# A change to a kernel

A Trainium2 kernel in raw Bass. Each change is traced through the code before it is run; then its result is given, and at the end why.

## The inputs

From the reference program:

~~~python
kernel_name = 'mk_pixart_resid_d4_seqx_r8_c10e00'
~~~

The reference program's inputs, by name, type and shape:

~~~text
x: float32 [64, 64, 128]
ctx_1024: float32 [64, 64, 128]
condB_tau: float32 [64]
fside_BxS2_0: float32 [64, 64]
condB_pt: float32 [64]
_lenS2: int32 [64]
L0_xcond_Wq: float32 [128, 128]
L0_xcond_bq: float32 [128]
L0_xcond_Wk: float32 [128, 128]
L0_xcond_bk: float32 [128]
L0_xcond_Wv: float32 [128, 128]
L0_xcond_bv: float32 [128]
L0_xcond_Wo: float32 [128, 128]
L0_xcond_bo: float32 [128]
L0_ffn_g_info: float32 [12, 2, 128]
L0_ffn_W_qkv: float32 [128, 384]
L0_ffn_W_proj: float32 [128, 128]
L0_ffn_b_proj: float32 [128]
L1_xcond_Wq: float32 [128, 128]
L1_xcond_bq: float32 [128]
L1_xcond_Wk: float32 [128, 128]
L1_xcond_bk: float32 [128]
L1_xcond_Wv: float32 [128, 128]
L1_xcond_bv: float32 [128]
L1_xcond_Wo: float32 [128, 128]
L1_xcond_bo: float32 [128]
L1_ffn_Wg: float32 [128, 8]
L1_ffn_We: float32 [128, 128]
L1_ffn_be: float32 [128]
L2_xcond_W_a: float32 [128, 128]
L2_xcond_W_c: float32 [128, 256]
L2_ffn_gate_w: float32 [128, 8]
L2_ffn_sh_gate: float32 [128, 256]
L2_ffn_sh_up: float32 [128, 256]
L2_ffn_sh_down: float32 [256, 128]
L2_ffn_rt_gate: float32 [8, 128, 256]
L2_ffn_rt_up: float32 [8, 128, 256]
L2_ffn_rt_down: float32 [8, 256, 128]
L3_xcond_Wq: float32 [128, 128]
L3_xcond_bq: float32 [128]
L3_xcond_Wk: float32 [128, 128]
L3_xcond_bk: float32 [128]
L3_xcond_Wv: float32 [128, 128]
L3_xcond_bv: float32 [128]
L3_xcond_Wo: float32 [128, 128]
L3_xcond_bo: float32 [128]
L3_ffn_Wr: float32 [8, 128]
L3_ffn_br: float32 [8]
L3_ffn_W1: float32 [8, 512, 128]
L3_ffn_b1: float32 [8, 512]
L3_ffn_W2: float32 [8, 128, 512]
L3_ffn_b2: float32 [8, 128]
~~~

## The kernel

This version passes the check below. Parts that the changes do not touch are left out, as marked.

~~~python
from contextlib import ExitStack
import numpy as np
import concourse.bass as bass
from concourse import mybir
from concourse.alu_op_type import AluOpType as ALU
ACT = mybir.ActivationFunctionType
AX = mybir.AxisListType
F32 = mybir.dt.float32
BF16 = mybir.dt.bfloat16
I32 = mybir.dt.int32
U32 = mybir.dt.uint32
B, S, D = 64, 64, 128
H, E = 16, 8
G = H // 2
TOK = B * S
TILES = TOK // 128
CHUNK = 512
# ... lines 18 to 22 left out
NE = 8
CAP = TOK // NE
WINDOW, DEV_POW = 16.0, 128.0
BIG = float(2 ** 60)
SLOTS = -(-(TOK // 128 + 8 - 1) // 4) * 4
TWO_ONES = float(np.array([0x3F803F80], np.uint32).view(np.float32)[0])
UNIT = 4
UNITS = B // UNIT
RG = 4
# ... lines 32 to 38 stand in the diff
for _n, _w in CST:
    CST_AT[_n] = CST_COLS
    CST_COLS += _w
def constants():
    p = np.arange(128)
# ... lines 44 to 46 left out
    parts = {
        "ident": np.eye(128),
        "v_mask": key_copy[:, None] == lane_copy[None, 0:16],
        "add_left": (add_row < 6) & (add_row // 3 == add_col),
        "head4": head[:, None] % HPR == np.arange(HPR)[None, :],
        "heads_pad": np.concatenate([np.zeros((128, 16)), head[:, None] == np.arange(H)[None, :], np.zeros((128, 16))], axis=1),
        "heads_rep": head[:, None] == p[None, :] % H,
        "mean_h": (p[:, None] // H == np.arange(CHUNKS)[None, :]) * (-0.5 / H),
        "first_w": NE - np.arange(NE)[None, :] + 0 * p[:, None],
# ... lines 56 to 63 stand in the diff
        "slot_no": np.arange(SLOTS)[None, :] + 0 * p[:, None],
        "row_no": 128 * (SLOTS + np.arange(TILES))[None, :] + p[:, None],
        "spare_row": 128 * np.arange(SLOTS)[None, :] + p[:, None],
    }
    return np.concatenate([parts[n] for n, _ in CST], axis=1).astype(np.float32)
def wait_reuse(eng, semaphore, value):
    if not isinstance(value, int) or value > 0:
        eng.wait_ge(semaphore, value)
def pipeline(eng, count, period, lag, step):
    first = -(-max(lag + 1, period) // period)
    for k in range(first * period):
        step(k, k // period, k % period, lambda l, k=k: k - l >= 0)
    with eng.Fori(first, count // period) as turn:
# ... lines 77 to 83 left out
def build(nc, a, out):
    ctx = ExitStack()
    with ctx:
        def sb(name, shape, dt=F32):
            return ctx.enter_context(nc.sbuf_tensor(name, shape, dt))
# ... lines 89 to 92 left out
        X = sb("X", [128, TILES, D])
        ctxT = sb("ctxT", [128, TOK])
        QT = sb("QT", [128, TILES * (D + 2)])
        ROW = [D + 2, D + 1]
# ... lines 97 to 102 left out
        def const(name, rows=128):
            return cst[0:rows, CST_AT[name]:CST_AT[name] + dict(CST)[name]]
        ident = const("ident")
        v_mask = const("v_mask")
        head4 = const("head4")
        heads_pad = const("heads_pad")
        heads_rep = const("heads_rep")
        mean_h = const("mean_h")
        first_w = const("first_w")
# ... lines 112 to 119 stand in the diff
        slot_no = const("slot_no")
        row_no = const("row_no")
        spare_row = const("spare_row")
        gcol = sb("gcol", [128, 2])
# ... lines 124 to 127 left out
        REG_ROWS = HPR * REG
# ... lines 129 to 150 left out
        rt = sb("rt", [128, 4, NE, TILES])
# ... lines 152 to 157 left out
        logit = sb("logit", [128, NE, TILES])
        oh = sb("oh", [128, NE, TILES])
# ... lines 160 to 165 left out
        xl = [work[1][:, 2 * CHUNK + TPC * (D + 2) * i:2 * CHUNK + TPC * (D + 2) * (i + 1)] for i in range(2)]
# ... lines 167 to 172 left out
        gate = sb("gate", [128, 4, TILES])
        guide_pad = gate[:, :, :].rearrange("p j t -> p (j t)")[:, 0:3 * H]
        ones128 = sb("ones128", [128, 128])
# ... lines 176 to 189 left out
        rw = sb("rw", [128, 2, NE])
        rb = sb("rb", [128, NE])
# ... lines 192 to 197 left out
        slot_row = sb("slot_row", [128, SLOTS], I32)
# ... lines 199 to 203 left out
        by_row = lambda x, m: x[:, 0:TPC * ROW[m]].rearrange("p (t d) -> p t d", d=ROW[m])
# ... lines 205 to 211 left out
        XS_ROWS = NE * TOK + (SLOTS - TILES) * 128
        xs_dram = [nc.dram_tensor(f"xs_dram{m}", [XS_ROWS, ROW[m]], F32).ap() for m in range(2)]
        ys_dram = nc.dram_tensor("ys_dram", [SLOTS * 128 + TOK, D], F32).ap()
        ps_sc = pb("ps_sc", RG)
        ps_pt = pb("ps_pt", 2)
        psT = pb("psT", 1)
# ... lines 218 to 220 left out
        last_xT = [ctxT[:, 2560 + 512 * i:3072 + 512 * i] for i in range(3)]
        psS = [ps_sc[:, 512 * i:512 * i + 512] for i in range(2)]
        psP = [ps_sc[:, 1024 + 512 * i:1536 + 512 * i] for i in range(2)]
        psO = [ps_pt[:, 512 * i:512 * i + 512] for i in range(2)]
# ... lines 225 to 275 left out
        route_pe = sem("route_pe")
        logit_half = sem("logit_half")
        logit_ready = sem("logit_ready")
# ... lines 279 to 309 left out
        group_step = sem("group_step")
        group_scan = sem("group_scan")
        group_rank = sem("group_rank")
        placed = sem("placed")
        counted = sem("counted")
# ... lines 315 to 320 stand in the diff
        group_norm = sem("group_norm")
        row_norm = sem("row_norm")
        row_norm_v = sem("row_norm_v")
        pair_turned = sem("pair_turned")
        pair_xT = sem("pair_xT")
        pair_logits = sem("pair_logits")
        logits_kept = sem("logits_kept")
        experts_loaded = sem("experts_loaded")
        tiles_loaded = [sem(f"tiles_loaded{i}") for i in range(2)]
# ... lines 330 to 348 left out
        e_y = sem("e_y")
        b2_loaded = sem("b2_loaded")
        ones_again = sem("ones_again")
# ... lines 352 to 361 stand in the diff
        g_loaded = sem("g_loaded")
        sim_step = sem("sim_step")
        sim_pe = sem("sim_pe")
# ... lines 365 to 388 left out
        SHARED_LN = [2, 3, 4, 5, 6]
        MOE = [(5, 256, SLOTS, 0), (7, 512, SLOTS, SLOTS)]
# ... lines 391 to 396 left out
        def _(sp):
            sp.dma_start(ctxT[:, 0:1024], a["ctxT"][:, 0:1024]).then_inc(ctx_first, 16)
            sp.dma_start(cst[:, :], a["cst"]).then_inc(cst_loaded, 16)
            sp.dma_start(tau_b[:, :], a["condB_tau"].rearrange("(o b) -> o b", o=1).broadcast_to([128, B])).then_inc(side_loaded, 16)
# ... lines 401 to 408 left out
            sp.dma_start(bo[:, :, :].rearrange("p l d -> p (l d)"), a["bo"].broadcast_to([128, 4 * D])).then_inc(w_loaded, 16)
            for l in range(1, 4):
                sp.dma_start(W[l][:, :, :], a["W"][l].rearrange("j d e -> d j e")).then_inc(w_loaded, 16)
            for q in range(4):
                sp.dma_start(X[:, 8 * q:8 * q + 8, :], xv[:, 8 * q:8 * q + 8, :]).then_inc(x_loaded, 16)
            sp.dma_start(w1f[:, 0:NE], a["L1_ffn_Wg"]).then_inc(w1f_loaded, 16)
            sp.dma_start(w1f[:, NE:NE + D], a["L1_ffn_We"]).then_inc(w1f_loaded, 16)
            sp.dma_start(be[:, :], a["L1_ffn_be"].broadcast_to([128, D])).then_inc(w1f_loaded, 16)
# ... lines 417 to 419 left out
            for h in range(2):
                sp.dma_start(gcols[64 * h:64 * h + 64, 0, :], a["pt2"][h:h + 1, :].broadcast_to([64, TILES])).then_inc(l2_loaded, 16)
            sp.dma_start(rw[:, 0, :], a["L2_ffn_gate_w"]).then_inc(mw_loaded, 16)
            sp.dma_start(rw[:, 1, :], a["L3_ffn_WrT"]).then_inc(mw_loaded, 16)
            sp.dma_start(rb[:, :], a["L3_ffn_br"].broadcast_to([128, NE])).then_inc(mw_loaded, 16)
            def zero_rows(m):
# ... lines 426 to 428 left out
                sp.dma_start(xs_dram[m].rearrange("(t p r) d -> p t (r d)", p=128, r=2),
                             zeros.unsqueeze(1).broadcast_to([128, n, 2 * ROW[m]])).then_inc(zeroed, 16)
            wmaskb_by_tile = [wmaskb[32 * j:32 * j + 32, :] for j in range(2)]
            sp.wait_ge(delta_split, 5)
            for r in range(RG):
                for h in range(2):
                    for j in range(3):
                        at = 32 * r + 3 * h + j
# ... lines 437 to 456 left out
            def mixture(m):
                ln, F, tiles, before = MOE[m]
# ... lines 459 to 473 left out
                else:
# ... lines 475 to 479 left out
                    for e in range(NE):
                        at = NE * n + 512 * e
                        sp.wait_ge(pv_ready, units_before[3] + -(-(at + 512) // vb_unit))
                        sp.dma_start(wv[:, at:at + 512].rearrange("p (j d) -> p j d", j=4),
                                     a["L3_ffn_W2T"][e].rearrange("(j p) d -> p j d", p=128)).then_inc(experts_loaded, 16)
                    sp.wait_ge(staged, 2 * units_before[4])
                    sp.dma_start(b2_all, a["L3_ffn_b2"].broadcast_to([128, NE * D])).then_inc(b2_loaded, 16)
                sp.wait_ge(place_step, PLACE_STEPS[m + 1])
                rows = [sp.alloc_register(f"row{m}{i}") for i in range(4)]
# ... lines 489 to 502 stand in the diff
                for q in range(4):
                    sp.dma_start(QT[:, 0:TOK].rearrange("p (t d) -> p t d", d=D)[:, 8 * q:8 * q + 8, :],
                                 ys_rows[:, 8 * q:8 * q + 8, :]).then_inc(rows_back[q], 16)
# ... lines 506 to 508 left out
            for q in range(4):
                sp.wait_ge(x_updated, TILES * 7 + 8 * q + 8)
                sp.dma_start(ov[:, 8 * q:8 * q + 8, :], X[:, 8 * q:8 * q + 8, :]).then_inc(stored, 16)
            sp.wait_ge(stored, 64)
        @block.gpsimd
        def _(pool):
            pool.memset(ones128[:, :], 1.0).then_inc(consts_ready, 1)
# ... lines 516 to 518 left out
            pool.tensor_copy(add_l[:, :], const("add_left")).then_inc(consts_ready, 1)
            pool.wait_ge(half_ready, 1)
            for i in range(2):
                rows = slice(64 * i, 64 * i + 64)
                pool.wait_ge(consts_ready, 2 + 2 * i)
                pool.memset(v_groups[rows, :, 1 - i, :], 0.0).then_inc(consts_ready, 1)
                pool.memset(v_groups[rows, :, i, E], 1.0).then_inc(consts_ready, 1)
            pool.wait_ge(consts_ready, 6)
            def attention(l):
                wb = units_before[l]
                pool.wait_ge(w_loaded, W_DMAS * 16)
                def stage(u):
# ... lines 531 to 533 left out
                    for h in range(2):
                        at = (u * UNIT + 2 * h) * S
                        pool.tensor_tensor(
                            by_head[:, 2 * h:2 * h + 2, :, :],
                            KT[:, at:at + 2 * S].rearrange("p (b k) -> p b k", k=S).unsqueeze(2).broadcast_to([128, 2, HPR, S]),
                            head4.unsqueeze(1).unsqueeze(3).broadcast_to([128, 2, HPR, S]), ALU.mult).then_inc(staged, 1)
                def add_bias(u):
                    t = 2 * u
                    pool.tensor_tensor(X[:, t:t + 2, :], X[:, t:t + 2, :], bo[:, l, :].unsqueeze(1).broadcast_to([128, 2, D]),
# ... lines 543 to 548 left out
                add_bias(1)
                for u in range(2, UNITS):
                    stage(u)
# ... lines 552 to 561 stand in the diff
                        pool.wait_ge(scored, q + 1)
# ... lines 563 to 573 stand in the diff
                    pool.wait_ge(q_ready, CHUNKS + c + 1)
                    q = QT[:, CHUNK * c:CHUNK * c + CHUNK]
                    pool.tensor_tensor(sq[c], q, q, ALU.mult).then_inc(squared, 1)
# ... lines 577 to 583 left out
                pool.partition_all_reduce(ext[:, 2:4], ext[:, 0:2], CHUNKS, bass.bass_isa.ReduceOp.max).then_inc(sim_pool, 2)
# ... lines 585 to 610 left out
            def mixture(m):
                ln, F, tiles, before = MOE[m]
                if m == 0:
                    pool.wait_ge(x_updated, TILES * 4)
# ... lines 615 to 622 stand in the diff
                    pool.wait_ge(e_y, before + k + 1)
                    pool.sem_inc(slot_free, 1)
                    pool.indirect_dma_start(ys_dram[:, :], bass.IndirectOffsetOnAxis(to_row[u // 4][:, u % 4:u % 4 + 1], 0),
                                            ys[u // 4][:, 128 * (u % 4):128 * (u % 4) + 128], None).then_inc(rows_out[u // 4], 16)
                pipeline(pool, tiles, 8, 0, put_back)
# ... lines 628 to 630 left out
            for i in range(2):
                rows = slice(64 * i, 64 * i + 64)
                if i == 1:
                    pool.wait_ge(ones_again, 2)
                pool.memset(v_groups[rows, :, 1 - i, :], 0.0).then_inc(ones_again, 1)
                pool.memset(v_groups[rows, :, i, E], 1.0).then_inc(ones_again, 1)
# ... lines 637 to 640 left out
        def _(v):
# ... lines 642 to 645 left out
            def split3(x, parts, counter, n):
                v.tensor_copy(parts[:, 0, :], x[:, 1, :]).then_inc(counter, 1)
                v.wait_ge(counter, n + 1)
                v.tensor_tensor(x[:, 2, :], x[:, 1, :], parts[:, 0, :], ALU.subtract).then_inc(counter, 1)
# ... lines 650 to 652 left out
                v.tensor_tensor(x[:, 1, :], x[:, 2, :], parts[:, 1, :], ALU.subtract).then_inc(counter, 1)
# ... lines 654 to 657 left out
            def windows():
# ... lines 659 to 665 left out
                v.tensor_scalar(wmask[:, 0, :], idx_row[0:64, :], winb[:, 2:3], -BIG, ALU.is_lt, ALU.mult).then_inc(win_step, 1)
                v.wait_ge(win_step, 5)
                v.tensor_scalar(wmask[:, 1, :], idx_row[0:64, :], winb[:, 3:4], -BIG, ALU.is_gt, ALU.mult).then_inc(win_step, 1)
                v.wait_ge(win_step, 6)
                v.tensor_tensor(wmaskb[:, :], wmask[:, 0, :], wmask[:, 1, :], ALU.min).then_inc(win_step, 1)
                v.tensor_scalar(gcols[:, 1, :], gcols[:, 0, :], idx_col, None, ALU.subtract).then_inc(gcol_step, 1)
# ... lines 672 to 677 left out
            def tile_stats(ln, t):
# ... lines 679 to 682 left out
                v.bn_stats(stats[:, bass.ds(t, 1), :].rearrange("p o c -> p (o c)"),
                           X[:, bass.ds(t, 1), :].rearrange("p o d -> p (o d)")).then_inc(stats_ready, 1)
# ... lines 685 to 705 left out
            def newton(ts, counter, n, done, j):
# ... lines 707 to 713 left out
                v.scalar_tensor_tensor(nmr[:, ts], lnw[:, 0, ts], -0.5, rstd[:, ts], ALU.mult, ALU.mult).then_inc(done, 1)
            def normalise_half(ln, k, u):
# ... lines 716 to 718 left out
                for j in range(TPC // 2, TPC):
                    t = k * TPC + j
                    v.tensor_scalar(xn[u][:, j, :], X[:, bass.ds(t, 1), :].rearrange("p o d -> p (o d)"),
                                    rstd[:, bass.ds(t, 1)], nmr[:, bass.ds(t, 1)], ALU.mult, ALU.add).then_inc(xn_half, 1)
            def take_values(l, c, slot):
                v.wait_ge(v_proj, CHUNKS * l + c + 1)
                v.tensor_copy(v_groups[0:64, bass.ds(c * CHUNKS * G, CHUNKS * G), 0, 0:E],
                              psO[slot][0:64, :].rearrange("p (g d) -> p g d", d=E)).then_inc(v_ready, 1)
# ... lines 727 to 735 left out
            def prepare(l, ln, tau):
                def step(k, turn, u, live):
                    if live(0):
                        normalise_half(ln, k, u)
                    if live(1):
                        s = (u + 1) % 2
                        v.wait_ge(xt_in_psum, CHUNKS * ln + k)
                        v.tensor_copy(xts[s][:, :], (psT, psY)[s][:, :]).then_inc(xt_ready, 1)
# ... lines 744 to 755 left out
            def attention(l):
                wb = units_before[l]
                masked = l == 1
                def scores(u):
# ... lines 760 to 763 left out
                    for t in range(2):
                        v.tensor_reduce(mx4[:, :, HPR * t:HPR * t + HPR], sc[:, :, HPR * t:HPR * t + HPR], AX.X,
# ... lines 766 to 771 left out
                    for t in range(2):
                        g = slice(HPR * t, HPR * t + HPR)
                        v.wait_ge(max_ready, 2 * n + t + 1)
                        v.tensor_tensor(pr[:, t], sc[:, :, g], mx4[:, :, g].unsqueeze(3).broadcast_to([128, RG, HPR, S]),
                                        ALU.subtract).then_inc(shifted, 1)
                def values(u):
# ... lines 778 to 787 stand in the diff
                    v.tensor_tensor(o_rows[:, :].rearrange("p (g d) -> p g d", d=E), o[:, :, 0:E],
                                    rden[:, :].unsqueeze(2).broadcast_to([128, 2 * H, E]), ALU.mult).then_inc(ots_ready, 1)
                def mix_registers(u):
# ... lines 791 to 808 left out
                for u in range(UNITS + 3):
                    if u < UNITS:
# ... lines 811 to 813 left out
                    elif l == 0 and u == UNITS:
                        windows()
                        guides()
                    elif masked and u < UNITS + 2:
                        mix_registers(u - 2)
                    if l == 3 and u == UNITS:
# ... lines 820 to 885 stand in the diff
                v.wait_ge(group_norm, 16)
# ... lines 887 to 896 stand in the diff
                v.wait_ge(zeroed, 32)
                def rows(k):
                    for t in range(k * TPC + TPC // 2, k * TPC + TPC):
                        v.tensor_scalar(rows_of_x[0][:, t, 0:D], X[:, t, :], rstd[:, t:t + 1], nmr[:, t:t + 1],
                                        ALU.mult, ALU.add).then_inc(xn_half, 1)
                v.wait_ge(norm_ready, 2 * 5 + 2)
                rows(0)
                rows(1)
                for k in range(2 * GROUPS + 2):
# ... lines 906 to 912 stand in the diff
                        v.wait_ge(score_act, q + 1)
                        ts = slice(8 * q, 8 * q + 8)
                        v.tensor_scalar(rows_of_x[0][:, ts, D + 1], gate[:, 2, ts], 0.5, 0.5, ALU.mult, ALU.add).then_inc(scored, 1)
                        place(0, q)
                    if k + 2 < CHUNKS:
                        rows(k + 2)
# ... lines 919 to 922 left out
            def shared_hidden(c):
                for j in range(2):
# ... lines 925 to 927 left out
                    v.tensor_tensor(sh_h[c % 2][j][:, :], sc2[j][:, :], psP[j][:, :], ALU.mult).then_inc(sh_hid, 1)
            def shared_add(c):
                v.wait_ge(sh_out, c + 1)
                xc = X[:, c * TPC:c * TPC + TPC, :].rearrange("p t d -> p (t d)")
                v.tensor_tensor(xc, psO[0][:, :], xc, ALU.add).then_inc(sh_added, 1)
            def classes():
# ... lines 934 to 951 left out
                v.tensor_reduce(ext[:, 0:1], sim, AX.XY, ALU.max).then_inc(sim_step, 1)
                v.tensor_reduce(ext[:, 1:2], sim, AX.XY, ALU.min, negate=True).then_inc(sim_step, 1)
# ... lines 954 to 956 left out
                v.tensor_scalar(simr, psT[0:CHUNKS, :], ext[:, 3:4], ext[:, 4:5], ALU.add, ALU.is_gt).then_inc(sim_step, 1)
# ... lines 958 to 964 left out
                v.tensor_tensor(clsb[:, 5, :], clsb[:, 1, :], clsb[:, 0, :], ALU.subtract).then_inc(neg_ready, 1)
# ... lines 966 to 1024 left out
            def routing():
                n = 0
                by_tile = lambda x: x.rearrange("p e t -> p t e")
# ... lines 1028 to 1046 left out
                flat = lambda j: rt[:, j, :, :].rearrange("p e t -> p (e t)")
# ... lines 1048 to 1119 left out
            def mixture(m):
                ln, F, tiles, before = MOE[m]
# ... lines 1122 to 1221 left out
        def _(act):
# ... lines 1223 to 1228 left out
            def normalise(ln, k, u):
                wait_reuse(act, xt_in_psum, CHUNKS * ln + k - 1)
                tiles = TPC // 2 if ln in SHARED_LN else TPC
# ... lines 1232 to 1258 left out
            def attention(l):
# ... lines 1260 to 1277 left out
                def four_roots(j):
                    ts = slice(4 * j, 4 * j + 4)
# ... lines 1280 to 1410 left out
            def mixture(m):
                ln, F, tiles, before = MOE[m]
                def rows(k):
# ... lines 1414 to 1478 left out
        def _(pe):
            pe.wait_ge(w0_loaded, 32)
            as_bf16 = cst[:, 0:256].bitcast(BF16)
            def keep_clock(bank, n):
                for _ in range(n):
                    pe.matmul(bank, as_bf16[:, 0:128], as_bf16, start=True, stop=True)
# ... lines 1485 to 1523 left out
            def attention(l):
# ... lines 1525 to 1534 left out
                def scores(u):
# ... lines 1536 to 1538 left out
                    for r in range(RG):
                        rows = slice(32 * r, 32 * r + (3 if masked else 6))
# ... lines 1541 to 1550 left out
                    for t in range(2):
                        for b in range(2):
                            at = (UNIT * u + 2 * t + b) * S
                            for r in range(RG):
                                rows = slice(32 * r, 32 * r + 32)
# ... lines 1556 to 1559 left out
                def turn(u, c):
# ... lines 1561 to 1563 left out
                    for r in range(RG):
                        at = 1024 * (c // 2) + 256 * r + 128 * (c % 2)
# ... lines 1566 to 1568 left out
                def values(u, c):
# ... lines 1570 to 1574 left out
                    for r in range(RG):
                        g = 2 * r + j
                        for b in range(2):
                            at = 512 * c + 128 * r + 64 * b
# ... lines 1579 to 1601 left out
                def turn_pair(p):
                    pe.wait_ge(row_norm, 2 * p + 2)
                    for t in range(2):
# ... lines 1605 to 1614 stand in the diff
                    if u < UNITS:
                        scores(u)
                    if u == 0:
                        if masked:
                            pe.wait_ge(reg_masked, REG_STEPS)
                        keep_clock(psO[1], 18)
                    if u == UNITS:
                        pe.wait_ge(shifted, 2 * (wb + UNITS))
                    if u >= UNITS:
                        keep_clock(psS[0], 5)
# ... lines 1625 to 1628 left out
                    if 1 <= u <= UNITS:
                        turn(u - 1, 0)
                        turn(u - 1, 1)
                        values(u - 1, 0)
                        turn(u - 1, 2)
                    if u >= 2:
# ... lines 1635 to 1642 stand in the diff
                        values(u - 1, 2)
                        values(u - 1, 3)
                if l == 3:
                    last_groups()
                elif l == 0:
                    keep_clock(psS[0], 18)
                elif l == 2:
                    pe.wait_ge(l2_loaded, 80)
                    keep_clock(psS[0], 4)
# ... lines 1652 to 1658 stand in the diff
                mm.then_inc(pair_turned, 1)
# ... lines 1660 to 1701 stand in the diff
                wait_reuse(pe, xt_ready, CHUNKS * ln + k - 1)
                for j in range(TPC):
                    mm = pe.transpose((psT, psY)[u][:, 128 * j:128 * j + 128], xn[u][:, j, :], ident)
                mm.then_inc(xt_in_psum, 1)
            def ranks():
                pe.wait_ge(route_step, 5)
                cols = oh[:, :, :].rearrange("p e t -> p (e t)")
                pe.matmul(psO[0][:, 0:256], ones128[:, :], cols, start=True, stop=True).then_inc(rank_ready, 1)
                pe.matmul(psO[1][:, 0:256], upto, cols, start=True, stop=True).then_inc(rank_ready, 1)
            def project_a(c):
                wait_reuse(pe, a_ready, c - 1)
                pe.matmul(psP[c % 2][:, :], wa[:, 0, :], ctxT[:, c * CHUNK:c * CHUNK + CHUNK], start=True, stop=True).then_inc(a_in_psum, 1)
            def mix_ctx(c):
                pe.wait_ge(a_ready, CHUNKS)
                wait_reuse(pe, z_ready, c - 1)
                for t in range(TPC * c, TPC * c + TPC):
                    at = 128 * (t % TPC)
# ... lines 1719 to 1777 left out
            def mixture(m):
                ln, F, tiles, before = MOE[m]
# ... lines 1780 to 1788 left out
                def logits(c):
                    pe.wait_ge(xt_ready, CHUNKS * ln + c + 1)
                    if c % 2 == 0 and c > 0:
                        pe.wait_ge(logit_ready, c // 2)
                        pe.wait_ge(group_step, GROUP_STEPS * (c // 2 - 1) + 6)
                    for j in range(TPC):
                        at = 32 * (c % 2) + NE * j
# ... lines 1796 to 1798 left out
                def shared_in(c):
                    for j in range(2):
                        for half, ps, made, free in ((0, psS, sh_gate, sh_act), (1, psP, sh_up, sh_hid)):
                            wait_reuse(pe, free, 2 * c + j - 1)
                            at = NE * 512 + 256 * half + 128 * j
                            pe.matmul(ps[j][:, :], wv[:, at:at + 128], KT[:, c * CHUNK:c * CHUNK + CHUNK],
                                      start=True, stop=True).then_inc(made, 1)
                def shared_down(c):
                    pe.wait_ge(sh_hid, 2 * c + 2)
                    wait_reuse(pe, sh_added, c)
                    for t in range(TPC):
                        for j in range(2):
                            at = (NE + 1) * 512 + 128 * j
# ... lines 1812 to 1814 left out
                if m == 0:
# ... lines 1816 to 1829 left out
                    pe.wait_ge(placed, GROUPS)
                    count(0, psO[1][:, 128:128 + NE])
                    for c in range(GROUPS, CHUNKS + 1):
                        if c < CHUNKS:
                            shared_in(c)
                        if c > GROUPS:
                            shared_down(c - 1)
# ... lines 1837 to 1845 stand in the diff
                pe.wait_ge(place_step, PLACE_STEPS[m + 1])
                w_out_at = (NE + 1) * 512 + 256 if m == 0 else NE * IN_COLS[1]
                experts = [pe.alloc_register(f"expert{m}{i}") for i in range(4)]
                expert_in = lambda i: pe.snap(experts[i], min_val=0, max_val=NE - 1)
                def expert_step(k, turn, u, live):
                    s = u % 2
                    if live(0):
                        if m == 0:
                            pe.wait_ge(e_scaled, k + 1)
                        elif u % 4 == 0:
                            pe.wait_ge(tiles_loaded[u // 4], 64 * (tiles // 8) * m + 64 * (turn + 1))
                        wait_reuse(pe, e_xT, before + k - 1)
                        pe.transpose((psT, psY)[s][:, 0:128], by_row(xl[u // 4], m)[:, u % 4, 0:D], ident).then_inc(e_turned, 1)
# ... lines 1859 to 1878 left out
            def classes():
# ... lines 1880 to 1898 left out
                pe.matmul(psT[0:CHUNKS, :], mean_h, n2[4][:, :], start=True, stop=True).then_inc(sim_pe, 1)
                for c in range(5, CHUNKS):
                    own(c)
            def registers():
# ... lines 1903 to 1907 left out
                def step(k, turn, u, live):
                    s, r = u, (u + 1) % 2
                    if live(0):
# ... lines 1911 to 1913 left out
                        for b in range(4):
                            at = k * 4 * S + S * b
                            for g in range(RG):
                                rows = slice(32 * g, 32 * g + 32)
# ... lines 1918 to 1931 left out
                    if live(2):
# ... lines 1933 to 1935 left out
                        by_group = Pt[s][:, 0:4 * RG * REG_ROWS].rearrange("p (b g q) -> p g b q", b=4, g=RG)
# ... lines 1937 to 2018 left out
~~~

## The check

Each version is built for the chip and then run in the instruction-level simulator with its race detector on. The run must end, and the outputs must be finite and agree with the reference within bounds. A version can fail by a data race, a semaphore race, a deadlock, NaN or inf, wrong values, a read of memory that it has not written, or a refusal by the build. The simulator fills memory that was never written with NaN and refuses most reads of bytes that still belong to an earlier tile.

## Change 1, to the kernel above

~~~diff
--- before.py
+++ after.py
@@ -32,7 +32,8 @@
 HPR = H // RG
 CST = [("ident", 128), ("v_mask", 16), ("add_left", 128), ("head4", HPR), ("heads_pad", 48),
        ("heads_rep", 128), ("mean_h", 8), ("first_w", NE), ("not_first", 256), ("upto", 128), ("below", 128),
-       ("not_first8", 64), ("region", 64), ("idx_row", 64),
+       ("not_first8", 64), ("not_first12", 96), ("not_first4", 32), ("region8", 64), ("region12", 96), ("region4", 32),
+       ("idx_row", 64),
        ("idx_col", 1), ("half_f", 128), ("slot_no", SLOTS), ("row_no", TILES), ("spare_row", SLOTS)]
 CST_AT = {}
 CST_COLS = 0
@@ -56,8 +57,8 @@
         "not_first": np.tile(np.arange(TILES) > 0, NE)[None, :] + 0 * p[:, None],
         "upto": p[:, None] <= p[None, :],
         "below": -1.0 * (p[:, None] > p[None, :]),
-        "not_first8": np.tile(np.arange(8) > 0, NE)[None, :] + 0 * p[:, None],
-        "region": (p[:, None] == 0) * (np.repeat(np.arange(NE) * TOK, 8)[None, :] - 1.0),
+        **{f"not_first{n}": np.tile(np.arange(n) > 0, NE)[None, :] + 0 * p[:, None] for n in (8, 12, 4)},
+        **{f"region{n}": (p[:, None] == 0) * (np.repeat(np.arange(NE) * TOK, n)[None, :] - 1.0) for n in (8, 12, 4)},
         "idx_row": np.arange(S)[None, :] + 0 * p[:, None],
         "idx_col": p[:, None] % S,
         "half_f": p[None, :] // S == p[:, None],
@@ -112,8 +113,8 @@
         not_first = const("not_first")
         upto = const("upto")
         below = const("below")
-        not_first8 = const("not_first8")
-        region = const("region")
+        not_first_of = {n: const(f"not_first{n}") for n in (8, 12, 4)}
+        region = {n: const(f"region{n}") for n in (8, 12, 4)}
         idx_row = const("idx_row")
         idx_col = const("idx_col")
         half_f = const("half_f", 2)
@@ -315,6 +316,7 @@
         score_act = sem("score_act")
         scattered = sem("scattered")
         nearly_out = sem("nearly_out")
+        mark = sb("mark", [128, 1])
         chain_step = sem("chain_step")
         group_root = sem("group_root")
         group_log = sem("group_log")
@@ -352,10 +354,18 @@
         PLACE_STEPS = [0, 12, 24]
         GROUPS = CHUNKS // 2
         GROUP_STEPS = 7
-        by_group = lambda x: x.rearrange("p (q e t) -> p q e t", q=GROUPS, e=NE)
+        GROUP_TILES = [[(8 * q, 8) for q in range(GROUPS)], [(0, 8), (8, 12), (20, 4), (24, 4), (28, 4)]]
         one_row = lambda x: x.rearrange("p e t -> p (e t)")
-        ROUTE = [[by_group(one_row(x)) for x in (logit[:, :, :], oh[:, :, :], rt[:, 0], rt[:, 1], rt[:, 2], rt[:, 3])],
-                 [by_group(x) for x in (logit3, oh3, *rt3)]]
+        ROUTE = [[one_row(x) for x in (logit[:, :, :], oh[:, :, :], rt[:, 0], rt[:, 1], rt[:, 2], rt[:, 3])],
+                 [logit3, oh3, *rt3]]
+        def flat_part(m, j, q):
+            first, n = GROUP_TILES[m][q]
+            return ROUTE[m][j][:, NE * first:NE * (first + n)]
+        def part(m, j, q):
+            return flat_part(m, j, q).rearrange("p (e t) -> p e t", e=NE)
+        LOGIT_AT = {t: 288 + NE * (t - (24 if q == 4 else first)) for q, (first, n) in enumerate(GROUP_TILES[1]) for t in range(first, first + n)}
+        rank_at = lambda q: psT[:, 384:384 + NE * GROUP_TILES[1][q][1]]
+        KEEP_AT, BEST_AT, RANK_AT = {8: 0, 14: 1, 16: 2}, {9: 0, 15: 1, 17: 2}, {10: 0, 16: 1}
         PAIR_AT, PAIRS = 5, 13
         CHAIN_STEPS = 7
         gauss_ready = sem("gauss_ready")
@@ -489,14 +499,15 @@
                 for j in range(4):
                     sp.reg_load(rows[j], slot_row[0:1, j:j + 1])
                 sp.wait_ge(scattered, 16 * TILES * (m + 1))
-                for k in range(tiles):
-                    g, j = k // 4, k % 4
-                    if j == 0 and g >= 2:
+                for g in range(tiles // 4):
+                    if g > 0:
+                        for j in range(4):
+                            sp.reg_load(rows[j], slot_row[0:1, 4 * g + j:4 * g + j + 1])
+                    at = [sp.snap(rows[j], min_val=0, max_val=XS_ROWS - 128) for j in range(4)]
+                    if g >= 2:
                         sp.wait_ge(e_xT, before + 4 * g - 4)
-                    if g > 0:
-                        sp.reg_load(rows[j], slot_row[0:1, k:k + 1])
-                    at = sp.snap(rows[j], min_val=0, max_val=XS_ROWS - 128)
-                    sp.dma_start(by_row(xl[g % 2], m)[:, j, :], xs_dram[m][bass.ds(at, 128), :]).then_inc(tiles_loaded[g % 2], 16)
+                    for j in range(4):
+                        sp.dma_start(by_row(xl[g % 2], m)[:, j, :], xs_dram[m][bass.ds(at[j], 128), :]).then_inc(tiles_loaded[g % 2], 16)
                 for i in range(2):
                     sp.wait_ge(rows_out[i], 16 * (tiles // 2) * (m + 1))
                 ys_rows = ys_dram[SLOTS * 128:, :].rearrange("(t p) d -> p t d", p=128)
@@ -552,10 +563,9 @@
                     add_bias(u)
                     if l == 3 and u in (12, 13, 14):
                         scatter(1, 0, 3 * (u - 12), min(3 * (u - 12) + 3, 8))
-                    if l == 3 and u == UNITS - 1:
-                        scatter(1, 1, 0, 8)
             def scatter(m, q, first, last):
-                ts = slice(8 * q, 8 * q + 8)
+                at, n = GROUP_TILES[m][q]
+                ts = slice(at, at + n)
                 if first == 0:
                     pool.wait_ge(placed, GROUPS * m + q + 1)
                     if m == 0:
@@ -563,11 +573,11 @@
                     else:
                         pool.tensor_copy(rows_of_x[1][:, ts, D], row_no[:, ts]).then_inc(numbered, 1)
                         pool.wait_ge(numbered, q + 2)
-                for t in range(8 * q + first, 8 * q + last):
+                for t in range(at + first, at + last):
                     pool.indirect_dma_start(xs_dram[m][:, :], bass.IndirectOffsetOnAxis(dest[:, t:t + 1], 0),
                                             rows_of_x[m][:, t, :], None).then_inc(scattered, 16)
                     if m == 1 and t == TILES - 3:
-                        pool.sem_inc(nearly_out, 1)
+                        pool.memset(mark[:, :], 0.0).then_inc(nearly_out, 1)
             pool.tensor_copy(ident8[:, :], ident[0:CHUNKS, 0:CHUNKS]).then_inc(consts_ready, 1)
             def classes():
                 for c in range(CHUNKS):
@@ -615,8 +625,8 @@
                     pool.tensor_copy(rows_of_x[0][:, :, D], row_no).then_inc(numbered, 1)
                     pool.wait_ge(numbered, 1)
                     pool.wait_ge(zeroed, 32)
-                for q in range(0 if m == 0 else 2, GROUPS):
-                    scatter(m, q, 0, 8)
+                for q in range(m, len(GROUP_TILES[m])):
+                    scatter(m, q, 0, GROUP_TILES[m][q][1])
                 def put_back(k, turn, u, live):
                     if u % 4 == 0:
                         pool.wait_ge(row_nos, before // 4 + 2 * turn + u // 4 + 1)
@@ -778,10 +788,10 @@
                     n = wb + u
                     o = psT[:, 0:288].rearrange("p (g d) -> p g d", d=E + 1)
                     v.wait_ge(pv_ready, n + 1)
-                    if l == 3 and u in (7, 11, 15):
-                        keep_logits((u - 7) // 4, psT[:, 288:352])
-                    if l == 3 and u in (9, 13):
-                        rank_of(1, (u - 9) // 4, psT[:, 352:416])
+                    if l == 3 and u + 1 in KEEP_AT:
+                        keep_logits(KEEP_AT[u + 1])
+                    if l == 3 and u + 1 in RANK_AT:
+                        rank_of(1, RANK_AT[u + 1], rank_at(RANK_AT[u + 1]))
                     v.reciprocal(rden[:, :], o[:, :, E]).then_inc(rden_ready, 1)
                     v.wait_ge(rden_ready, n + 1)
                     wait_reuse(v, o_turned, n)
@@ -820,66 +830,67 @@
                         four_variances(6)
                     if l == 3 and u in (4, 6, 8, 10, 12, 14, 16):
                         four_norms((u - 4) // 2)
-                    if l == 3 and u in (9, 13, 17):
-                        best_of(1, (u - 9) // 4)
+                    if l == 3 and u in BEST_AT:
+                        best_of(1, BEST_AT[u])
                     if 1 <= u <= UNITS:
                         values(u - 1)
                     if 2 <= u <= UNITS + 1:
                         update(u - 2)
-                    if l == 3 and u in (10, 14):
-                        place(1, (u - 10) // 4)
+                    if l == 3 and u in RANK_AT:
+                        place(1, RANK_AT[u])
                     behind = 2 if l == 3 else 3
                     if behind <= u < UNITS + behind:
                         for t in (2 * (u - behind), 2 * (u - behind) + 1):
                             tile_stats(UPD_OF[l] + 1, t)
                     if l == 3 and u == UNITS + 1:
                         four_variances(7)
-                        rank_of(1, 2, psT[:, 352:416])
+                        rank_of(1, 2, rank_at(2))
+                        place(1, 2)
                         four_norms(7)
-                        place(1, 2)
             def four_variances(j):
                 v.wait_ge(stats_ready, TILES * 7 + 4 * j + 4)
                 variance(slice(4 * j, 4 * j + 4), chain_step, CHAIN_STEPS * j)
             def four_norms(j):
                 v.wait_ge(group_root, j + 1)
                 newton(slice(4 * j, 4 * j + 4), chain_step, CHAIN_STEPS * j + 5, group_norm, 2 * j + 1)
-            def keep_logits(q, ps):
-                v.wait_ge(pair_logits, 4 * q + 4)
-                v.tensor_tensor(ROUTE[1][0][:, q], ps.rearrange("p (t e) -> p e t", e=NE),
-                                rb[:, :].unsqueeze(2).broadcast_to([128, NE, 8]), ALU.add).then_inc(logits_kept, 1)
+            def keep_logits(q):
+                first, n = GROUP_TILES[1][q]
+                at = LOGIT_AT[first]
+                v.wait_ge(pair_logits, (first + n) // 2)
+                v.tensor_tensor(part(1, 0, q), psT[:, at:at + NE * n].rearrange("p (t e) -> p e t", e=NE),
+                                rb[:, :].unsqueeze(2).broadcast_to([128, NE, n]), ALU.add).then_inc(logits_kept, 1)
             def best_of(m, q):
-                lg, one, diff, eq, scan, _ = ROUTE[m]
+                lg, one, diff, eq = [part(m, j, q) for j in range(4)]
+                first, size = GROUP_TILES[m][q]
                 n = GROUP_STEPS * (GROUPS * m + q)
-                ts = slice(8 * q, 8 * q + 8)
-                by_tile = lambda x: x[:, q].rearrange("p e t -> p t e")
-                over = lambda j: gate[:, j, ts].unsqueeze(1).broadcast_to([128, NE, 8])
+                ts = slice(first, first + size)
+                by_tile = lambda x: x.rearrange("p e t -> p t e")
+                over = lambda j: gate[:, j, ts].unsqueeze(1).broadcast_to([128, NE, size])
                 if m == 0:
                     v.wait_ge(logit_ready, q + 1)
                 else:
                     v.wait_ge(logits_kept, q + 1)
                 v.tensor_reduce(gate[:, 0, ts], by_tile(lg), AX.X, ALU.max).then_inc(group_step, 1)
                 v.wait_ge(group_step, n + 1)
-                v.tensor_tensor(diff[:, q], lg[:, q], over(0), ALU.subtract).then_inc(group_step, 1)
+                v.tensor_tensor(diff, lg, over(0), ALU.subtract).then_inc(group_step, 1)
                 v.wait_ge(group_step, n + 2)
-                v.scalar_tensor_tensor(eq[:, q], diff[:, q], 0.0, first_w.unsqueeze(2).broadcast_to([128, NE, 8]),
+                v.scalar_tensor_tensor(eq, diff, 0.0, first_w.unsqueeze(2).broadcast_to([128, NE, size]),
                                        ALU.is_equal, ALU.mult).then_inc(group_step, 1)
                 v.wait_ge(group_step, n + 3)
                 v.tensor_reduce(gate[:, 1, ts], by_tile(eq), AX.X, ALU.max).then_inc(group_step, 1)
                 v.wait_ge(group_step, n + 4)
-                v.tensor_tensor(one[:, q], eq[:, q], over(1), ALU.is_equal).then_inc(group_step, 1)
+                v.tensor_tensor(one, eq, over(1), ALU.is_equal).then_inc(group_step, 1)
                 v.wait_ge(group_step, n + 5)
-                flat = lambda x: x[:, q].rearrange("p e t -> p (e t)")
-                v.tensor_tensor_scan(flat(scan), not_first8, flat(one), 0.0, ALU.mult, ALU.add).then_inc(group_scan, 1)
+                v.tensor_tensor_scan(flat_part(m, 4, q), not_first_of[size], flat_part(m, 1, q), 0.0, ALU.mult, ALU.add).then_inc(group_scan, 1)
             def rank_of(m, q, ps):
-                _, one, _, _, _, at = ROUTE[m]
                 v.wait_ge(group_rank, GROUPS * m + q + 1)
-                v.tensor_tensor(at[:, q], ps.rearrange("p (e t) -> p e t", e=NE), one[:, q], ALU.mult).then_inc(group_step, 1)
+                v.tensor_tensor(part(m, 5, q), ps.rearrange("p (e t) -> p e t", e=NE), part(m, 1, q), ALU.mult).then_inc(group_step, 1)
             def place(m, q):
-                at = ROUTE[m][5]
                 n = GROUP_STEPS * (GROUPS * m + q)
-                ts = slice(8 * q, 8 * q + 8)
+                first, size = GROUP_TILES[m][q]
+                ts = slice(first, first + size)
                 v.wait_ge(group_step, n + 6)
-                v.tensor_reduce(gate[:, 1, ts], at[:, q].rearrange("p e t -> p t e"), AX.X, ALU.add).then_inc(group_step, 1)
+                v.tensor_reduce(gate[:, 1, ts], part(m, 5, q).rearrange("p e t -> p t e"), AX.X, ALU.add).then_inc(group_step, 1)
                 v.wait_ge(group_step, n + 7)
                 v.tensor_copy(dest[:, ts], gate[:, 1, ts]).then_inc(placed, 1)
             def last_groups():
@@ -887,10 +898,11 @@
                 for t in range(30, TILES):
                     v.tensor_scalar(rows_of_x[1][:, t, 0:D], X[:, t, :], rstd[:, t:t + 1], nmr[:, t:t + 1],
                                     ALU.mult, ALU.add).then_inc(row_norm_v, 1)
-                keep_logits(3, psT[:, 288:352])
-                best_of(1, 3)
-                rank_of(1, 3, psT[:, 352:416])
-                place(1, 3)
+                for q in (3, 4):
+                    keep_logits(q)
+                    best_of(1, q)
+                    rank_of(1, q, rank_at(q))
+                    place(1, q)
             def dispatch():
                 norms(5)
                 v.wait_ge(mw_loaded, 48)
@@ -906,7 +918,7 @@
                     q = (k - 2) // 2
                     if k % 2 == 0 and q >= 0:
                         v.wait_ge(route_pe, CHUNKS + 2 * q + 2)
-                        v.tensor_copy(ROUTE[0][0][:, q], psO[1][:, 0:64].rearrange("p (t e) -> p e t", e=NE)).then_inc(logit_ready, 1)
+                        v.tensor_copy(part(0, 0, q), psO[1][:, 0:64].rearrange("p (t e) -> p e t", e=NE)).then_inc(logit_ready, 1)
                         best_of(0, q)
                     elif q >= 0:
                         rank_of(0, q, psO[1][:, 64:128])
@@ -1605,10 +1617,11 @@
                         mm = pe.transpose(psY[:, 128 * t:128 * t + 128], rows_of_x[1][:, 2 * p + t, 0:D], ident)
                     mm.then_inc(pair_turned, 1)
                 def route_pair(p):
-                    if p % 4 == 0:
-                        wait_reuse(pe, logits_kept, p // 4)
+                    for q, (first, n) in enumerate(GROUP_TILES[1]):
+                        if 2 * p == first:
+                            wait_reuse(pe, logits_kept, q)
                     for t in range(2):
-                        mm = pe.matmul(psT[:, 288 + NE * ((2 * p + t) % 8):288 + NE * ((2 * p + t) % 8) + NE],
+                        mm = pe.matmul(psT[:, LOGIT_AT[2 * p + t]:LOGIT_AT[2 * p + t] + NE],
                                        pair_and_o[p % 2][:, 128 * t:128 * t + 128], rw[:, 1, :], start=True, stop=True)
                     mm.then_inc(pair_logits, 1)
                 for u in range(UNITS + 2):
@@ -1635,8 +1648,8 @@
                         project(u - 2)
                     if l == 3 and u >= PAIR_AT:
                         route_pair(u - PAIR_AT)
-                    if l == 3 and u in (10, 14):
-                        rank(1, (u - 10) // 4, psT[:, 352:416])
+                    if l == 3 and u in RANK_AT:
+                        rank(1, RANK_AT[u], rank_at(RANK_AT[u]))
                     if 1 <= u <= UNITS:
                         values(u - 1, 1)
                         turn(u - 1, 3)
@@ -1652,7 +1665,7 @@
                     for c in range(4):
                         project_a(c)
             def last_groups():
-                rank(1, 2, psT[:, 352:416])
+                rank(1, 2, rank_at(2))
                 pe.wait_ge(row_norm, 2 * PAIRS + 2)
                 for t in range(2):
                     mm = pe.transpose(psS[0][:, 128 * t:128 * t + 128], rows_of_x[1][:, 2 * PAIRS + t, 0:D], ident)
@@ -1660,42 +1673,47 @@
                 pe.wait_ge(group_step, GROUP_STEPS * (GROUPS + 2) + 6)
                 pe.wait_ge(pair_xT, 1)
                 for t in range(2):
-                    mm = pe.matmul(psT[:, 288 + NE * (2 + t):296 + NE * (2 + t)], last_xT[0][:, 128 * t:128 * t + 128], rw[:, 1, :],
-                                   start=True, stop=True)
+                    at = LOGIT_AT[2 * PAIRS + t]
+                    mm = pe.matmul(psT[:, at:at + NE], last_xT[0][:, 128 * t:128 * t + 128], rw[:, 1, :], start=True, stop=True)
                 mm.then_inc(pair_logits, 1)
-                keep_clock(psP[1], 8)
+                keep_clock(psP[1], 2)
                 pe.wait_ge(row_norm, 30)
                 pe.wait_ge(row_norm_v, 2)
                 for t in range(TPC):
                     mm = pe.transpose(psS[1][:, 128 * t:128 * t + 128], rows_of_x[1][:, 28 + t, 0:D], ident)
                 mm.then_inc(pair_turned, 1)
+                rank(1, 3, rank_at(3))
                 pe.wait_ge(pair_xT, 2)
+                pe.wait_ge(group_step, GROUP_STEPS * (GROUPS + 3) + 6)
                 for t in range(TPC):
-                    mm = pe.matmul(psT[:, 320 + NE * t:328 + NE * t], last_xT[1][:, 128 * t:128 * t + 128],
+                    mm = pe.matmul(psT[:, LOGIT_AT[28 + t]:LOGIT_AT[28 + t] + NE], last_xT[1][:, 128 * t:128 * t + 128],
                                    rw[:, 1, :], start=True, stop=True)
                 mm.then_inc(pair_logits, 2)
-                rank(1, 3, psT[:, 352:416])
+                rank(1, 4, rank_at(4))
                 count(1, psS[0][:, 0:NE])
-            so_far = lambda m, q: ROUTE[m][4][:, q, :, 7:8]
+            so_far = lambda m, q: part(m, 4, q)[:, :, GROUP_TILES[m][q][1] - 1:GROUP_TILES[m][q][1]]
             def rank(m, q, at):
-                _, one, _, _, scan, _ = ROUTE[m]
-                flat = lambda x: x[:, q].rearrange("p e t -> p (e t)")
-                pe.wait_ge(group_scan, GROUPS * m + q + 1)
+                n = GROUP_TILES[m][q][1]
                 if m == 0:
                     wait_reuse(pe, placed, q - 1)
+                    pe.wait_ge(logit_ready, q + 1)
+                    wait_reuse(pe, group_step, GROUP_STEPS * (q - 1) + 6 if q else 0)
                 else:
                     wait_reuse(pe, placed, GROUPS + q)
                     wait_reuse(pe, logits_kept, q + 1)
-                pe.matmul(at, below, flat(one), start=True, stop=False)
-                pe.matmul(at, ones128[:, :], flat(scan), start=False, stop=False)
+                pe.matmul(at, ones128[:, :], region[n], start=True, stop=False)
+                wait_reuse(pe, group_scan, GROUPS * m + q)
                 for p in range(q):
-                    pe.matmul(at.rearrange("p (e t) -> p e t", e=NE), ones128[:, :], so_far(m, p).broadcast_to([128, NE, 8]),
+                    pe.matmul(at.rearrange("p (e t) -> p e t", e=NE), ones128[:, :], so_far(m, p).broadcast_to([128, NE, n]),
                               start=False, stop=False)
-                pe.matmul(at, ones128[:, :], region, start=False, stop=True).then_inc(group_rank, 1)
+                pe.wait_ge(group_scan, GROUPS * m + q + 1)
+                pe.matmul(at, below, flat_part(m, 1, q), start=False, stop=False)
+                pe.matmul(at, ones128[:, :], flat_part(m, 4, q), start=False, stop=True).then_inc(group_rank, 1)
             def count(m, at):
-                for q in range(GROUPS):
+                groups = len(GROUP_TILES[m])
+                for q in range(groups):
                     mm = pe.matmul(at, ones128[:, :], so_far(m, q).rearrange("p e t -> p (e t)"),
-                                   start=(q == 0), stop=(q == GROUPS - 1))
+                                   start=(q == 0), stop=(q == groups - 1))
                 mm.then_inc(counted, 1)
             def turn_x(ln, k, u):
                 normalised(ln, k)
@@ -1837,9 +1855,9 @@
                 else:
                     pe.wait_ge(experts_loaded, 16 * (5 + 2 * NE))
                 if m == 1:
-                    pe.wait_ge(placed, GROUPS * 2)
+                    pe.wait_ge(placed, GROUPS + len(GROUP_TILES[1]))
                     pe.wait_ge(nearly_out, 1)
-                    keep_clock(psP[1], 28)
+                    keep_clock(psP[1], 26)
                 if m == 0:
                     pe.wait_ge(sh_added, CHUNKS)
                     pe.wait_ge(down_loaded, 16)
~~~

### Trace

1. Hunks in order.
- CST and constants: `not_first8`/`region` become families for n = 8, 12, 4; `cst` widens by 384 − 128 = 256 columns, 1 KiB per partition.
- Semaphore block: new SBUF tensor `mark` [128,1].
- `GROUP_TILES`: m = 0 stays 4×8 tiles; m = 1 is (0,8),(8,12),(20,4),(24,4),(28,4). `ROUTE` is flat; `part`, `flat_part`, `LOGIT_AT`, `rank_at` and the three schedules are new.
- SP: the slot loop goes by fours, with four snaps before the `e_xT` wait.
- Pool: the u = 15 scatter moves into `mixture`; `nearly_out` comes from a memset.
- DVE: keep, best, rank_of and place are re-timed; `place(1, 2)` precedes `four_norms(7)`; groups 3 and 4 run last.
- PE: `route_pair` columns, `rank` order and waits, the tail, `count`, and the `placed` wait.

2. Constants. Each width equals 8n: 64, 96, 32. `np.tile(np.arange(n) > 0, NE)` gives 8n columns, and `np.repeat(np.arange(NE) * TOK, n)` gives 8n, in the e-major, t-minor order that `part` uses. The first CST entries keep their place, so `cst[:, 0:256].bitcast(BF16)` still reads `ident` and its neighbours. Growth is 1 KiB plus `mark`; the allocations are partly left out, so no total can be formed.

3. Layout. `flat_part` takes columns 8·first to 8·(first+n): 0–64, 64–160, 160–192, 192–224, 224–256. These are disjoint and fill 256. For m = 0 they equal the old (q e t) blocks. The index order logit, one, diff, eq, scan, at = 0..5 matches the old unpacking. Whether other left-out code uses `ROUTE` or aliases `logit3` is not shown.

4. PSUM columns in psT. `o` uses 0:288. Group 1 logits use 288:384, and `rank_at(1)` is 384:480, inside the 512-column bank. Group 3 uses 288:320 and group 4, with base 24, uses 320:352. Matmul, keep and rank read the same expressions, and no output crosses a bank.

5. Logit counts. Pair p is routed at PE trip u = p+5. `keep_logits` waits for (first+n)//2 = 4, 10, 12, 14, 16. Keep 0 runs in DVE trip 8 (`values(7)`), after pair 3 at PE trip 8. Keep 1 is in trip 14, after pair 9. Keep 2 is in trip 16, after pair 11. In the tail pair 13 makes 14 and the last matmuls add 2, making 16. Is reuse guarded? Pairs 4, 10, 12 begin groups 1, 2, 3 and wait for `logits_kept` 1, 2, 3, incremented in DVE trips 8, 14, 16, while PE is at trips 9, 15, 17. No cycle appears.

6. Rank counts in the loop. Best 0 at 9, rank and place 0 at 10; best 1 at 15, rank and place 1 at 16; best 2 at 17. `group_step` adds 7 per group in strict DVE order, so the base n = 7(4+q) holds: best_of adds 5, `rank_of` the sixth, place the seventh. PE `rank(1,1)` at trip 16 waits `placed` 5 (trip 10) and `logits_kept` 2 (trip 14), then `group_scan` 5 and 6; best 1 in trip 15 supplies the sixth. DVE `rank_of(1,1)` waits `group_rank` 6, issued before `values(15,1)` on PE. That order terminates.

7. The region matmul now starts before the scan is ready. Can it meet a DVE read of psT? At trips 10 and 16, `values(u-1, 0)` has already gone into that bank; its reuse wait is left out. DVE's own next psT read is behind `v.wait_ge(pv_ready, n + 1)`, and both `keep_logits` and `rank_of` sit after that line. For q = 2, `wait_reuse(pe, placed, GROUPS + q)` = 6 comes after `place(1,1)`, which follows every psT read in `values(15)`. For m = 0, psO[1] is read by the logit copy and by `rank_of`; `logit_ready` q+1 covers the copy and `group_step` 7(q−1)+6 covers the previous `rank_of`. DVE cannot reach copy q+1 before `rank_of(0,q)`, which needs this rank. Closed by those two waits.

8. Accumulation. The Trainium skill's PSUM page says a first matmul clears the written bits of the bank over its quadrants, and later ones add where set. The new first is the region matmul over all of `at`; the so_far, below and scan matmuls follow with `start=False`, and no other start matmul intervenes on this in-order queue. The operand sum is unchanged: integers below 2^24. `so_far` takes column size−1, the last scan value: 7, 11 or 3.

9. Does each rank operand have its producer? Earlier scans: `group_scan` ≥ 4m+q. Own one-hot and scan: ≥ 4m+q+1; the one-hot precedes the scan on DVE behind `group_step` n+5. All are covered.

10. Tail, PE against DVE. `rank(1,2)` → DVE `rank_of` gives `group_step` 7·6+6 = 48; PE waits 48 and writes tiles 26, 27; `pair_logits` = 14. DVE first does four_norms(7), waits `group_norm` 16, writes rows 30 and 31, then keep 3 and best 3. PE waits `row_norm` 30 and `row_norm_v` 2, then `rank(1,3)` waits `placed` 7, `logits_kept` 4, `group_scan` 8. `rank_of` 3 makes 55, which PE awaits before the last logit matmuls. Keep 4 waits for 16, best 4 makes scan 9, `rank(1,4)` waits `placed` 8, `logits_kept` 5, scan 9, and `group_rank` 9 frees `rank_of` 4. Does DVE ever need a later PE item? None found; each wait is on an item earlier in the other queue. Final `placed` is 4+5 = 9, equal to `GROUPS + len(GROUP_TILES[1])`.

11. Moving `place(1,2)` ahead of `four_norms(7)` touches only `group_step` and `placed`; `chain_step` numbering is separate. `rank_of(1,2)` already waited on PE's first tail item, so nothing new circles.

12. Pool. Group 0 is scattered in trips 12–14 as 3+3+2; `range(m, len(...))` gives groups 1–4 for m = 1: 12+4+4+4 = 24, so 32 in all, matching `16 * TILES * (m + 1)`. `numbered` waits q+2 = 2..6 with one increment per group. Rows are ready because each group's `placed` descends from their transposes. Tile 29 lies in group 4, so the `mark` memset fires once; it is an fp32 SBUF write that nobody reads.

13. SP. g = 0 uses the preloaded registers; g = 1..9 reload four and snap them, and use them before the next reload. Slot rows are final after `place_step`, so reading them ahead of `e_xT` is harmless. The buffer guard `before + 4 * g - 4` still stands ahead of all four DMAs; each group adds 64, and 5 groups per buffer match the consumer's 64·5·m + 64(turn+1). There are 40 snaps, as before, though four are now live at once.

14. Count. Five single-bank matmuls into psS[0], with start on q = 0 and stop on the last; `pair_xT` 1 released the earlier contents, and the scans are complete at 9.

15. Weighing. No fault is reached in the printed lines. The riskiest new access is the early region matmul into psT or psO[1], closed by the `placed`, `logits_kept`, `logit_ready` and `group_step` waits together with, for psT, the reuse wait of `values(u-1, 0)`. What remains is the unseen SBUF total and aliasing of the `ROUTE[1]` columns now written earlier. The forecast is a pass.

Verdict before the run: it passes the check (chance of passing: 82 in 100).

### Result

The version passed the check. It also gave the right result on a Trainium2 chip.

## Why change 1 passed

A near version failed with a data race:

~~~text
PsumBankConflict: PSUM bank conflict (core 0): DVE READ(ps_pt) and the earlier PE WRITE(ps_pt) both use PSUM bank 5, partitions 0-31, and nothing orders them: the earlier instruction is PE instruction #5159 and engine DVE is only synchronized with PE instructions through #5154.
Prior Instruction I-15313 :  PE Matmult out=[dt.float32@ps_pt_set+576:[[1024, 128], [1, 64]]] in=[dt.float32@cst_set+1172:[[1669, 128], [1, 64]], dt.float32@ones128_set:[[128, 128], [1, 128]]] start_tensor_calc=True stop_tensor_calc=False tile_size=(128, 128) tile_position=(0, 0) 
[cut]
~~~

From that version to this one:

~~~diff
--- before.py
+++ after.py
@@ -1697,4 +1697,6 @@
                 if m == 0:
                     wait_reuse(pe, placed, q - 1)
+                    pe.wait_ge(logit_ready, q + 1)
+                    wait_reuse(pe, group_step, GROUP_STEPS * (q - 1) + 6 if q else 0)
                 else:
                     wait_reuse(pe, placed, GROUPS + q)
~~~

The place most easily broken is `rank(0, q)`. The change issues its region matmul before the `group_scan` wait for the group's own scan. That later wait formerly held PE until DVE had finished both the logit copy and the previous `rank_of`. `wait_reuse(pe, placed, q - 1)` covers neither; the previous `rank_of` is still covered by the `group_step` wait in `logits(2q)`, earlier in the PE queue, but nothing covers the copy.

The message shows it. The PE write at `ps_pt_set+576` is `psO[1][:, 64:128]`. Its input at cst column 1172 is `region8`, and start is True with stop False, so it is the early matmul. A DVE read of bank 5 was synchronized only through PE #5154, not #5159. The read is the copy of `psO[1][:, 0:64]`: the previous `rank_of` was finished before `logits(2q)`, which waits for `group_step` 7(q−1)+6. The columns are disjoint from the copy's, yet the bank is shared, and the Trainium skill's PSUM page makes the rule bank × quadrant, not address.

The first added line restores the order: `pe.wait_ge(logit_ready, q + 1)` puts the copy first. The `group_step` wait for 7(q−1)+6 repeats the one in `logits(2q)`, which already puts `rank_of(0, q-1)` first. The next bank read, `rank_of(0, q)`, waits for `group_rank`, which the last matmul of the same rank raises. For m = 1, `pv_ready`, `placed`, `logits_kept` and, for q = 0 and 1, PE's `ots_ready` reuse wait in `values(u-1, 0)` order the psT reads.

The trace in hindsight. The forecast was right. Step 7 decided it: it asked whether the early region matmul could meet a DVE read and named the `logit_ready` and `group_step` waits that the near version lacked in `rank`; of these the `logit_ready` wait was the one needed. Recounted: 384 − 128 = 256 new cst columns, `pair_logits` 4, 10, 12, 14, 16, `group_step` 48 and 55, `placed` 9, 32 scatters and 40 slot loads per mixture all agree with the code. The pass settles the open doubts on the SBUF total and on aliasing under `ROUTE[1]`, which rested on left-out allocations. Step 7's remark on the psT reuse wait rested on left-out lines too.

To carry over. When the first matmul of an accumulation is moved ahead of a semaphore wait, list every other engine's access to that PSUM bank, disjoint columns included, that the moved wait used to order, and find a wait that still orders each.
